# A change to a kernel

A Trainium2 kernel in raw Bass for eight cores. Each change is traced through the code before it is run; then its result is given, and at the end why.

## The inputs

From the reference program:

~~~python
kernel_name = 'mk_recurrent_d1_jaxref_r8_26de62'
~~~

The reference program's inputs, by name, type and shape, before any split over the cores:

~~~text
L0_attn_hidden_states: float32 [2, 1024, 512]
L0_attn_up_w: float32 [128, 512]
L0_attn_gate_w: float32 [128, 512]
L0_attn_local_point: float32 [128]
L0_attn_local_approx_output: float32 [512, 128]
L0_attn_fuse_weight: float32 [512, 128, 6]
L0_attn_discount_factor: float32 [6]
L0_attn_ffn_gate_w: float32 [1248, 512]
L0_attn_ffn_up_w: float32 [1248, 512]
L0_attn_ffn_down_w: float32 [512, 1248]
L0_ffn_gate_t: int32 [1792, 512]
L0_ffn_up_t: int32 [1792, 512]
L0_ffn_down_t: int32 [512, 1792]
L0_ffn_gate_s: float32 [1792]
L0_ffn_up_s: float32 [1792]
L0_ffn_down_s: float32 [512]
~~~

## The kernel

This version passes the check below.

~~~python
import math
from contextlib import ExitStack
import concourse.bass as bass
from concourse import mybir
P = 128
F32 = mybir.dt.float32
F32R = mybir.dt.float32r
F16 = mybir.dt.float16
I32 = mybir.dt.int32
ALU = mybir.AluOpType
ACT = mybir.ActivationFunctionType
CORES = 8
ALL_ROWS = 2048
ROWS = ALL_ROWS // CORES
RT = ROWS // P
H = 512
KT = H // P
S = 128
G = 6
FA, FB = 1792, 1248
JA = FA // P
JB = (FB + P - 1) // P
CW = KT * P
CHUNK = 3 * CW
GATE, UP, DOWN = PARTS = tuple(slice(i * CW, (i + 1) * CW) for i in range(3))
ORDER = "BBABABAABAABABAABAABAAAB"
UNITS = len(ORDER)
NTH = [ORDER[:u].count(ORDER[u]) for u in range(UNITS)]
UNIT_A = [u for u in range(UNITS) if ORDER[u] == "A"]
UNIT_B = [u for u in range(UNITS) if ORDER[u] == "B"]
assert len(UNIT_A) == JA and len(UNIT_B) == JB
RAW = 6
INTS = 4
WD = 4
WB = 4
HB = 3
WARM = 20
SPLIT = 2
TERM_AFTER = {u: n // 2 for n, u in enumerate(UNIT_A) if n % 2 == 0}
FUSE_AFTER = {u: n // 2 for n, u in enumerate(UNIT_A) if n % 2 == 1}
XS = 2.0 ** 11
HALF = H // 2
EPS = 1e-5
KEEP = 2.5
RESULTS = ((0, slice(0, H)), (1, slice(0, HALF)), (1, slice(HALF, H)))
GSC, USC, LP, DISC = 0, JA, 2 * JA, 2 * JA + 1
VEC = 2 * JA + 1 + G
def build(nc, x, wA, wB, wlocal, wfuse, vec, dscale, out):
    with ExitStack() as ctx:
        def sb(name, shape, dt):
            return ctx.enter_context(nc.sbuf_tensor(name, shape, dt))
        def psum(name):
            return ctx.enter_context(nc.psum_tensor(name, [P, 512], F32))
        def sem(name):
            return ctx.enter_context(nc.semaphore(name))
        xrow = sb("xrow", [P, RT, H], F32)
        xn = sb("xn", [P, RT, H], F32)
        res = xn
        xhi = sb("xhi", [P, KT, ROWS], F32R)
        xlo = sb("xlo", [P, KT, ROWS], F32R)
        xhi16 = sb("xhi16", [P, KT, ROWS], F16)
        xlo16 = sb("xlo16", [P, KT, ROWS], F16)
        bn = sb("bn", [P, RT, 6], F32)
        mv = sb("mv", [P, RT, 2], F32)
        negm = sb("negm", [P, 1], F32)
        rstd = sb("rstd", [P, RT], F32)
        eps = sb("eps", [P, 1], F32)
        unused = sb("unused", [P, 2], F32)
        ident = sb("ident", [P, P], F32)
        idle = sb("idle", [P, ROWS], F16)
        raw = sb("raw", [P, RAW, CHUNK], F32)
        wint = sb("wint", [P, INTS, 2 * CW], F16)
        wdown = sb("wdown", [P, WD, CW], F32R)
        whi = sb("whi", [P, WB, CHUNK], F32R)
        wlo = sb("wlo", [P, WB, CHUNK], F32R)
        lraw = sb("lraw", [P, 2 * CW], F32)
        lhi = sb("lhi", [P, 2 * CW], F32R)
        llo = sb("llo", [P, 2 * CW], F32R)
        fraw = sb("fraw", [P, G + 1, H], F32)
        fhi = sb("fhi", [P, G + 1, H], F32R)
        flo = sb("flo", [P, G + 1, H], F32R)
        vecs = sb("vecs", [P, VEC], F32)
        em = sb("em", [P, G], F32)
        euler = sb("euler", [P, G], F32)
        minus = sb("minus", [P, G], F32)
        dsb = sb("dsb", [P, H], F32)
        sg = sb("sg", [P, 2, ROWS], F32)
        h32 = sb("h32", [P, 2, ROWS], F32)
        hhi = sb("hhi", [P, HB, ROWS], F32R)
        hlo = sb("hlo", [P, HB, ROWS], F32R)
        up = sb("up", [P, 2, ROWS], F32)
        delta = sb("delta", [P, ROWS], F32)
        near = sb("near", [P, ROWS], F32)
        thi = sb("thi", [P, G + 1, ROWS], F32R)
        tlo = sb("tlo", [P, G + 1, ROWS], F32R)
        g = lraw[:, :].rearrange("p (i h) -> p i h", i=RT)
        late = sb("late", [P, HALF], F32)
        pair = [(psum(f"gate{i}"), psum(f"up{i}")) for i in range(2)]
        acc_a = [psum(f"acc_a{i}") for i in range(RT)]
        acc_b = [psum(f"acc_b{i}") for i in range(RT)]
        last_bank = pair[1][0]
        s_x = [sem(f"s_x{i}") for i in range(RT)]
        s_vec = sem("s_vec")
        s_ds = sem("s_ds")
        s_local = [sem(f"s_local{i}") for i in range(2)]
        s_fuse = [sem(f"s_fuse{m}") for m in range(G + 1)]
        s_part = [[sem(f"s_part{u}_{p}") for p in range(3)] for u in range(SPLIT)]
        s_raw = [sem(f"s_raw{i}") for i in range(RAW)]
        s_out = [sem(f"s_out{i}") for i in range(RT + 1)]
        s_eps = sem("s_eps")
        s_idle = sem("s_idle")
        s_xhi16 = sem("s_xhi16")
        s_xlo16 = sem("s_xlo16")
        s_scales = sem("s_scales")
        s_zero = sem("s_zero")
        s_id = sem("s_id")
        s_bn = sem("s_bn")
        s_ag = sem("s_ag")
        s_sd = sem("s_sd")
        s_neg = sem("s_neg")
        s_rs = sem("s_rs")
        s_xn = [sem(f"s_xn{i}") for i in range(RT)]
        s_T = sem("s_T")
        s_xhi = sem("s_xhi")
        s_xlo = sem("s_xlo")
        s_lhi = sem("s_lhi")
        s_llo = sem("s_llo")
        s_em = sem("s_em")
        s_pow = sem("s_pow")
        s_fhi = sem("s_fhi")
        s_flo = sem("s_flo")
        s_int = sem("s_int")
        s_wdown = sem("s_wdown")
        s_whi = sem("s_whi")
        s_wlo = sem("s_wlo")
        s_gate = sem("s_gate")
        s_up = sem("s_up")
        s_silu = sem("s_silu")
        s_free = sem("s_free")
        s_hhi = sem("s_hhi")
        s_hlo = sem("s_hlo")
        s_down = sem("s_down")
        s_dve = sem("s_dve")
        s_term = sem("s_term")
        s_ascaled = sem("s_ascaled")
        s_g = sem("s_g")
        s_s = sem("s_s")
        s_res = sem("s_res")
        block = ctx.enter_context(nc.Block())
        def banks(u):
            return pair[(u + 1) % 2]
        def landed(u, part):
            if u < SPLIT:
                return s_part[u][part], 16
            return s_raw[u % RAW], 16 * (u // RAW + (u % RAW >= SPLIT))
        def turned(i):
            return acc_b[i][:, :].rearrange("p (k r) -> p k r", k=KT)
        @block.sync
        def _(sp):
            def source(u):
                n = NTH[u]
                return (wA if ORDER[u] == "A" else wB)[:, n * CHUNK:(n + 1) * CHUNK]
            def target(u):
                to = raw[:, u % RAW, :]
                return to.bitcast(I32) if ORDER[u] == "A" else to
            for i in range(RT):
                sp.dma_start(xrow[:, i, :], x[i * P:(i + 1) * P, :]).then_inc(s_x[i], 16)
            for n in range(2):
                part = slice((1 - n) * CW, (2 - n) * CW)
                sp.dma_start(lraw[:, part], wlocal[:, part]).then_inc(s_local[n], 16)
            for u in range(SPLIT):
                for p, part in enumerate(PARTS):
                    sp.dma_start(target(u)[:, part], source(u)[:, part]).then_inc(s_part[u][p], 16)
            for u in range(SPLIT, UNITS):
                before = u - RAW
                if before >= 0:
                    if ORDER[before] == "A":
                        sp.wait_ge(s_int, NTH[before] + 1)
                        sp.wait_ge(s_wdown, NTH[before] + 1)
                    else:
                        sp.wait_ge(s_wlo, 3 * NTH[before] + 3)
                sp.dma_start(target(u), source(u)).then_inc(s_raw[u % RAW], 16)
                if u in FUSE_AFTER:
                    m = FUSE_AFTER[u]
                    sp.dma_start(fraw[:, m, :], wfuse[:, m * H:(m + 1) * H]).then_inc(s_fuse[m], 16)
            sp.dma_start(dsb[:, :], dscale).then_inc(s_ds, 16)
            for n, (i, cols) in enumerate(RESULTS):
                sp.wait_ge(s_res, n + 1)
                sp.dma_start(out[i * P:(i + 1) * P, cols], res[:, i, cols]).then_inc(s_out[n], 16)
            for n in range(len(RESULTS)):
                sp.wait_ge(s_out[n], 16)
        @block.gpsimd
        def _(pool):
            pool.memset(ident[:, :], 0.0).then_inc(s_zero, 1)
            pool.wait_ge(s_zero, 1)
            pool.affine_select(out=ident[:, :], in_=ident[:, :], compare_op=ALU.not_equal, fill=1.0, base=0,
                               pattern=[[-1, P]], channel_multiplier=1).then_inc(s_id, 1)
            pool.memset(euler[:, :], math.e).then_inc(s_pow, 1)
            pool.wait_ge(s_neg, 1)
            pool.wait_ge(s_rs, 1)
            pool.tensor_scalar(xn[:, 0, :], xrow[:, 0, :], negm[:, 0:1], rstd[:, 0:1], ALU.add, ALU.mult)\
                .then_inc(s_xn[0], 1)
            for n in range(2):
                part = slice((1 - n) * CW, (2 - n) * CW)
                pool.wait_ge(s_local[n], 16)
                pool.tensor_scalar(lhi[:, part], lraw[:, part], 1.0, 1.0, ALU.mult, ALU.mult).then_inc(s_lhi, 1)
            pool.wait_ge(s_vec, 16)
            pool.tensor_scalar(minus[:, :], vecs[:, DISC:DISC + G], -1.0, 1.0, ALU.mult, ALU.mult).then_inc(s_pow, 1)
            pool.wait_ge(s_pow, 2)
            pool.tensor_tensor(minus[:, 1:G], minus[:, 1:G], vecs[:, DISC:DISC + G - 1], ALU.add).then_inc(s_pow, 1)
            pool.wait_ge(s_pow, 3)
            pool.tensor_tensor(em[:, :], euler[:, :], minus[:, :], ALU.pow).then_inc(s_em, 1)
        @block.scalar
        def _(act):
            def integers_down(u):
                a = NTH[u]
                act.wait_ge(*landed(u, 2))
                if a >= WD:
                    act.wait_ge(s_down, UNIT_A[a - WD] + 1)
                act.activation(wdown[:, a % WD, :], raw[:, u % RAW, DOWN].bitcast(I32), ACT.Copy).then_inc(s_wdown, 1)
            def weights_high(u, p):
                b = NTH[u]
                act.wait_ge(*landed(u, p))
                if b >= WB and p == 0:
                    act.wait_ge(s_down, UNIT_B[b - WB] + 1)
                act.activation(whi[:, b % WB, PARTS[p]], raw[:, u % RAW, PARTS[p]], ACT.Copy).then_inc(s_whi, 1)
            def fuse_high(m):
                act.wait_ge(s_fuse[m], 16)
                act.activation(fhi[:, m, :], fraw[:, m, :], ACT.Copy).then_inc(s_fhi, 1)
            act.dma_start(vecs[:, :], vec).then_inc(s_vec, 16)
            act.wait_ge(s_eps, 1)
            act.activation(unused[:, 0:1], eps[:, :], ACT.Sqrt)
            for i in range(RT):
                act.wait_ge(s_ag, i + 1)
                act.activation(rstd[:, i:i + 1], mv[:, i, 1:2], ACT.Sqrt, bias=eps[:, 0:1]).then_inc(s_sd, 1)
                if i == 0:
                    act.activation(negm[:, :], mv[:, 0, 0:1], ACT.Copy, scale=-1.0).then_inc(s_neg, 1)
            for i in range(RT):
                act.wait_ge(s_T, i + 1)
                act.activation(xhi[:, :, i * P:(i + 1) * P], turned(i), ACT.Copy).then_inc(s_xhi, 1)
            act.activation(unused[:, 1:2], eps[:, :], ACT.Silu)
            weights_high(0, 0)
            weights_high(0, 1)
            for i in range(RT):
                act.wait_ge(s_xlo, i + 1)
                act.activation(xhi16[:, :, i * P:(i + 1) * P], turned(i), ACT.Copy, scale=XS).then_inc(s_xhi16, 1)
            weights_high(0, 2)
            for p in range(3):
                weights_high(1, p)
            act.wait_ge(s_scales, 2)
            for u in range(UNITS):
                coming = ORDER[u + 2] if u + 2 < UNITS else None
                act.wait_ge(s_gate, u + 2)
                act.activation(sg[:, u % 2, :], banks(u)[0][:, 0:ROWS], ACT.Silu,
                               scale=vecs[:, GSC + NTH[u]:GSC + NTH[u] + 1] if ORDER[u] == "A" else 1.0).then_inc(s_silu, 1)
                if coming == "B":
                    weights_high(u + 2, 0)
                act.wait_ge(s_free, u + 2)
                if u >= HB:
                    act.wait_ge(s_down, u - HB + 1)
                act.activation(hhi[:, u % HB, :], h32[:, u % 2, :], ACT.Copy).then_inc(s_hhi, 1)
                if coming == "A":
                    integers_down(u + 2)
                if coming == "B":
                    weights_high(u + 2, 1)
                    weights_high(u + 2, 2)
                if u in FUSE_AFTER:
                    fuse_high(FUSE_AFTER[u])
            for i in range(RT):
                act.wait_ge(s_ascaled, i + 1)
                act.activation(g[:, i, :], g[:, i, :], ACT.Silu).then_inc(s_g, 1)
        @block.vector
        def _(dve):
            steps = [0]
            def link(ins):
                steps[0] += 1
                ins.then_inc(s_dve, 1)
                dve.wait_ge(s_dve, steps[0])
            def stats(i):
                dve.wait_ge(s_x[i], 16)
                dve.bn_stats(bn[:, i, :], xrow[:, i, :]).then_inc(s_bn, 1)
            def aggregate(i):
                dve.wait_ge(s_bn, i + 1)
                dve.bn_aggr(mv[:, i, :], bn[:, i, :]).then_inc(s_ag, 1)
            def inverse(i):
                dve.wait_ge(s_sd, i + 1)
                dve.reciprocal(rstd[:, i:i + 1], rstd[:, i:i + 1]).then_inc(s_rs, 1)
            def local_low(n):
                part = slice((1 - n) * CW, (2 - n) * CW)
                dve.wait_ge(s_lhi, n + 1)
                dve.tensor_tensor(llo[:, part], lraw[:, part], lhi[:, part].bitcast(F32), ALU.subtract).then_inc(s_llo, 1)
            def weights_low(u, p):
                b, part = NTH[u], PARTS[p]
                if b >= WB and p == 0:
                    dve.wait_ge(s_down, UNIT_B[b - WB] + 1)
                dve.wait_ge(s_whi, 3 * b + p + 1)
                dve.tensor_tensor(wlo[:, b % WB, part], raw[:, u % RAW, part], whi[:, b % WB, part].bitcast(F32),
                                  ALU.subtract).then_inc(s_wlo, 1)
            def integers(u):
                a = NTH[u]
                dve.wait_ge(*landed(u, 1))
                if a >= INTS:
                    dve.wait_ge(s_up, UNIT_A[a - INTS] + 2)
                dve.tensor_scalar(wint[:, a % INTS, :], raw[:, u % RAW, 0:2 * CW].bitcast(I32), 1.0, None, ALU.mult)\
                    .then_inc(s_int, 1)
            def fuse_low(m):
                dve.wait_ge(s_fhi, m + 1)
                dve.tensor_tensor(flo[:, m, :], fraw[:, m, :], fhi[:, m, :].bitcast(F32), ALU.subtract).then_inc(s_flo, 1)
            def local_out():
                distance, projection = banks(-1)
                dve.wait_ge(s_gate, 1)
                dve.tensor_scalar(delta[:, :], distance[:, 0:ROWS], vecs[:, LP:LP + 1], None, ALU.subtract).then_inc(s_dve, 1)
                dve.wait_ge(s_up, 1)
                dve.tensor_scalar(up[:, 0, :], projection[:, 0:ROWS], 1.0, None, ALU.mult).then_inc(s_free, 1)
                steps[0] += 1
                dve.wait_ge(s_dve, steps[0])
                link(dve.scalar_tensor_tensor(out=near[:, :], in0=delta[:, :], scalar=KEEP, in1=delta[:, :],
                                              op0=ALU.is_le, op1=ALU.mult))
                link(dve.scalar_tensor_tensor(out=near[:, :], in0=delta[:, :], scalar=-KEEP, in1=near[:, :],
                                              op0=ALU.is_ge, op1=ALU.mult))
                dve.wait_ge(s_free, 1)
            def term(m):
                old, new = up[:, (m + 1) % 2, :], up[:, m % 2, :]
                if m:
                    if m == 1:
                        dve.wait_ge(s_em, 1)
                    link(dve.scalar_tensor_tensor(out=new, in0=old, scalar=em[:, m - 1:m], in1=(near if m == 5 else delta)[:, :],
                                                  op0=ALU.mult, op1=ALU.mult))
                link(dve.tensor_scalar(thi[:, m, :], new, 1.0, None, ALU.mult))
                dve.tensor_tensor(tlo[:, m, :], new, thi[:, m, :].bitcast(F32), ALU.subtract).then_inc(s_term, 1)
            dve.memset(idle[:, :], 0.0).then_inc(s_idle, 1)
            dve.memset(eps[:, :], EPS).then_inc(s_eps, 1)
            stats(0)
            aggregate(0)
            stats(1)
            inverse(0)
            aggregate(1)
            inverse(1)
            dve.wait_ge(s_rs, 2)
            dve.tensor_scalar(xn[:, 1, :], xrow[:, 1, :], mv[:, 1, 0:1], rstd[:, 1:2], ALU.subtract, ALU.mult)\
                .then_inc(s_xn[1], 1)
            for i in range(RT):
                rows = slice(i * P, (i + 1) * P)
                dve.wait_ge(s_xhi, i + 1)
                dve.tensor_tensor(xlo[:, :, rows], turned(i), xhi[:, :, rows].bitcast(F32), ALU.subtract).then_inc(s_xlo, 1)
            local_low(0)
            local_low(1)
            weights_low(0, 0)
            weights_low(0, 1)
            dve.wait_ge(s_vec, 16)
            for scales in (slice(GSC, GSC + JA), slice(USC, USC + JA)):
                dve.tensor_scalar(vecs[:, scales], vecs[:, scales], 1.0 / XS, None, ALU.mult).then_inc(s_scales, 1)
            local_out()
            for i in range(RT):
                rows = slice(i * P, (i + 1) * P)
                dve.wait_ge(s_xhi16, i + 1)
                dve.scalar_tensor_tensor(out=xlo16[:, :, rows], in0=turned(i), scalar=XS, in1=xhi16[:, :, rows],
                                         op0=ALU.mult, op1=ALU.subtract).then_inc(s_xlo16, 1)
            weights_low(0, 2)
            for p in range(3):
                weights_low(1, p)
            dve.wait_ge(s_scales, 2)
            for u in range(UNITS):
                coming = ORDER[u + 2] if u + 2 < UNITS else None
                dve.wait_ge(s_up, u + 2)
                dve.wait_ge(s_silu, u + 1)
                dve.scalar_tensor_tensor(out=h32[:, u % 2, :], in0=banks(u)[1][:, 0:ROWS],
                                         scalar=vecs[:, USC + NTH[u]:USC + NTH[u] + 1] if ORDER[u] == "A" else 1.0,
                                         in1=sg[:, u % 2, :], op0=ALU.mult, op1=ALU.mult).then_inc(s_free, 1)
                if coming == "A":
                    integers(u + 2)
                if coming == "B":
                    weights_low(u + 2, 0)
                dve.wait_ge(s_hhi, u + 1)
                dve.tensor_tensor(hlo[:, u % HB, :], h32[:, u % 2, :], hhi[:, u % HB, :].bitcast(F32), ALU.subtract)\
                    .then_inc(s_hlo, 1)
                if coming == "B":
                    weights_low(u + 2, 1)
                    weights_low(u + 2, 2)
                if u in TERM_AFTER:
                    term(TERM_AFTER[u])
                if u in FUSE_AFTER:
                    fuse_low(FUSE_AFTER[u])
            dve.wait_ge(s_ds, 16)
            dve.wait_ge(s_down, UNIT_A[-1] + 1)
            for i in range(RT):
                dve.tensor_tensor(g[:, i, :], acc_a[i][:, :], dsb[:, :], ALU.mult).then_inc(s_ascaled, 1)
            def scaled(dst, part, i, cols):
                link(dve.tensor_tensor(dst, part, g[:, i, cols], ALU.mult))
            dve.wait_ge(s_g, RT)
            for n, (i, cols) in enumerate(RESULTS):
                if n < 2:
                    dve.wait_ge(s_s, n + 1)
                scaled(res[:, i, cols], acc_b[i][:, cols], i, cols)
                whole = dve.tensor_tensor(res[:, i, cols], res[:, i, cols], xrow[:, i, cols], ALU.add)
                if n < 2:
                    whole.then_inc(s_res, 1)
                else:
                    link(whole)
                    dve.wait_ge(s_s, n + 1)
                    scaled(late[:, :], last_bank[:, 0:HALF], i, cols)
                    dve.tensor_tensor(res[:, i, cols], res[:, i, cols], late[:, :], ALU.add).then_inc(s_res, 1)
        @block.tensor
        def _(pe):
            def keep_warm(n):
                for _ in range(n):
                    pe.matmul(pair[1][0][:, 0:ROWS], idle[:, 0:P], idle[:, :], start=True, stop=True)
            def times(bank, w, rows, first=False, final=False):
                for k in range(KT):
                    ins = pe.matmul(bank[:, 0:ROWS], w[:, k * P:(k + 1) * P], rows[:, k, :],
                                    start=(first and k == 0), stop=(final and k == KT - 1))
                return ins
            def local():
                distance, projection = banks(-1)
                far, near_by = slice(CW, 2 * CW), slice(0, CW)
                pe.wait_ge(s_xhi, RT)
                pe.wait_ge(s_lhi, 1)
                times(distance, lhi[:, far], xhi, first=True)
                pe.wait_ge(s_lhi, 2)
                times(projection, lhi[:, near_by], xhi, first=True)
                pe.wait_ge(s_llo, 1)
                times(distance, llo[:, far], xhi)
                pe.wait_ge(s_xlo, RT)
                times(distance, lhi[:, far], xlo, final=True).then_inc(s_gate, 1)
                times(projection, lhi[:, near_by], xlo)
                pe.wait_ge(s_llo, 2)
                times(projection, llo[:, near_by], xhi, final=True).then_inc(s_up, 1)
            def gate_up(u):
                n = NTH[u]
                if u >= 1:
                    pe.wait_ge(s_free, u)
                gate, up_bank = banks(u)
                if ORDER[u] == "A":
                    w = wint[:, n % INTS, :]
                    pe.wait_ge(s_int, n + 1)
                    if n == 0:
                        pe.wait_ge(s_xlo16, RT)
                    times(gate, w[:, GATE], xhi16, first=True)
                    times(gate, w[:, GATE], xlo16, final=True).then_inc(s_gate, 1)
                    times(up_bank, w[:, UP], xhi16, first=True)
                    times(up_bank, w[:, UP], xlo16, final=True).then_inc(s_up, 1)
                else:
                    hi, lo = whi[:, n % WB, :], wlo[:, n % WB, :]
                    pe.wait_ge(s_wlo, 3 * n + 1)
                    times(gate, hi[:, GATE], xhi, first=True)
                    times(gate, hi[:, GATE], xlo)
                    times(gate, lo[:, GATE], xhi, final=True).then_inc(s_gate, 1)
                    pe.wait_ge(s_wlo, 3 * n + 2)
                    times(up_bank, hi[:, UP], xhi, first=True)
                    times(up_bank, hi[:, UP], xlo)
                    times(up_bank, lo[:, UP], xhi, final=True).then_inc(s_up, 1)
            def down_passes(u):
                n = NTH[u]
                if ORDER[u] == "A":
                    wd = wdown[:, n % WD, :]
                    return [(hhi, wd), (hlo, wd)]
                wd = whi[:, n % WB, DOWN]
                return [(hhi, wd), (hlo, wd), (hhi, wlo[:, n % WB, DOWN])]
            def down(u):
                n = NTH[u]
                pe.wait_ge(s_hlo, u + 1)
                if ORDER[u] == "A":
                    pe.wait_ge(s_wdown, n + 1)
                    acc, last = acc_a, n == JA - 1
                else:
                    pe.wait_ge(s_wlo, 3 * n + 3)
                    if n == 0:
                        pe.wait_ge(s_xlo16, RT)
                    acc, last = acc_b, False
                passes = down_passes(u)
                for i in range(RT):
                    for p, (h, w) in enumerate(passes):
                        ins = pe.matmul(acc[i][:, :], h[:, u % HB, i * P:(i + 1) * P], w,
                                        start=(n == 0 and p == 0), stop=(last and p == len(passes) - 1))
                ins.then_inc(s_down, 1)
            def taylor_and_last_down(bank, i, cols, start):
                rows, u = slice(i * P, (i + 1) * P), UNITS - 1
                for m in range(G + 1):
                    for p, (a, w) in enumerate(((thi, fhi), (tlo, fhi), (thi, flo))):
                        pe.matmul(bank, a[:, m, rows], w[:, m, cols], start=(start and m == 0 and p == 0), stop=False)
                pe.wait_ge(s_hlo, UNITS)
                passes = down_passes(u)
                for p, (h, w) in enumerate(passes):
                    ins = pe.matmul(bank, h[:, u % HB, rows], w[:, cols], start=False, stop=(p == len(passes) - 1))
                ins.then_inc(s_s, 1)
            pe.wait_ge(s_idle, 1)
            keep_warm(WARM)
            pe.wait_ge(s_id, 1)
            for i in range(RT):
                pe.wait_ge(s_xn[i], 1)
                for k in range(KT):
                    ins = pe.transpose(acc_b[i][:, k * P:(k + 1) * P], xn[:, i, k * P:(k + 1) * P], ident[:, :])
                ins.then_inc(s_T, 1)
            local()
            for u in range(UNITS):
                gate_up(u)
                if u >= 2:
                    down(u - 2)
            down(UNITS - 2)
            pe.wait_ge(s_wlo, 3 * JB)
            pe.wait_ge(s_term, G + 1)
            pe.wait_ge(s_flo, G + 1)
            for n, (i, cols) in enumerate(RESULTS):
                if n == 2:
                    pe.wait_ge(s_free, UNITS)
                taylor_and_last_down(last_bank[:, 0:HALF] if n == 2 else acc_b[i][:, cols], i, cols, n == 2)
def kernel(**inputs):
    import numpy as np
    import concourse.bacc as bacc
    from concourse.bass_utils import run_bass_kernel_spmd as run
    def pad_tiles(w, tiles):
        return np.concatenate([w, np.zeros((tiles * P - w.shape[0], w.shape[1]), w.dtype)])
    def first(w, tiles):
        return pad_tiles(w, tiles).reshape(tiles, P, KT, P).transpose(3, 0, 2, 1).reshape(P, tiles, CW)
    def second(w, tiles):
        return pad_tiles(w.T, tiles).reshape(tiles, P, H).transpose(1, 0, 2)
    def chunks(gate, up, down, tiles):
        return np.stack([first(gate, tiles), first(up, tiles), second(down, tiles)], axis=2).reshape(P, tiles * CHUNK)
    a = {k: np.asarray(v) for k, v in inputs.items()}
    shared = {
        "wA": chunks(a["L0_ffn_gate_t"], a["L0_ffn_up_t"], a["L0_ffn_down_t"], JA),
        "wB": chunks(a["L0_attn_ffn_gate_w"], a["L0_attn_ffn_up_w"], a["L0_attn_ffn_down_w"], JB),
        "wlocal": np.concatenate([first(a["L0_attn_up_w"], 1)[:, 0], first(a["L0_attn_gate_w"], 1)[:, 0]], axis=1),
        "wfuse": np.concatenate([a["L0_attn_local_approx_output"].T[:, None], a["L0_attn_fuse_weight"].transpose(1, 2, 0)],
                                axis=1).reshape(P, (G + 1) * H),
        "vec": np.concatenate([a["L0_ffn_gate_s"].reshape(JA, P).T, a["L0_ffn_up_s"].reshape(JA, P).T,
                               a["L0_attn_local_point"].reshape(P, 1),
                               np.broadcast_to(a["L0_attn_discount_factor"], (P, G))], axis=1),
        "dscale": np.broadcast_to(a["L0_ffn_down_s"], (P, H)),
    }
    shared = {k: np.ascontiguousarray(v) for k, v in shared.items()}
    rows = a["L0_attn_hidden_states"].reshape(CORES, ROWS, H)
    maps = [{"x": np.ascontiguousarray(rows[c]), **shared} for c in range(CORES)]
    nc = bacc.Bacc("TRN2", target_bir_lowering=False, num_devices=CORES)
    order = ("x", "wA", "wB", "wlocal", "wfuse", "vec", "dscale")
    args = [nc.dram_tensor(f"in_{k}", maps[0][k].shape, mybir.dt.from_np(maps[0][k].dtype), kind="ExternalInput").ap()
            for k in order]
    out = nc.dram_tensor("out", (ROWS, H), F32, kind="ExternalOutput").ap()
    build(nc, *args, out)
    r = run(nc, [{f"in_{k}": v for k, v in m.items()} for m in maps], core_ids=list(range(CORES)))
    return np.concatenate([r.results[c]["out"] for c in range(CORES)]).reshape(2, ALL_ROWS // 2, H)
~~~

## The check

Each version is built for the chip and then run in the instruction-level simulator with its race detector on. The run must end, and the outputs must be finite and agree with the reference within bounds. A version can fail by a data race, a semaphore race, a deadlock, NaN or inf, wrong values, a read of memory that it has not written, or a refusal by the build. The simulator fills memory that was never written with NaN and refuses most reads of bytes that still belong to an earlier tile. The race detector takes semaphore waits and drains, with what follows from them, as order. Queue order serves between TensorE's matmuls and transposes, except in the row-tile case below; on another engine it does not order a compute instruction's write after an earlier compute instruction's read, whatever the distance. It also counts as data races, when nothing orders them, two engines on one PSUM bank and 32-partition quadrant, reads included; two matmuls from different row tiles of one tiling mode into one bank and quadrant; and two Pool instructions in which different Q7 cores both read or both write the same 16 partitions, the cores being counted from each operand's start partition. A wait on an engine's compute instruction covers its earlier compute instructions. Most reads of SBUF or PSUM bytes last written under another tensor's name are refused, padding included.

## Change 1, to the kernel above

~~~diff
--- before.py
+++ after.py
@@ -23,7 +23,7 @@
 CW = KT * P
 CHUNK = 3 * CW
 GATE, UP, DOWN = PARTS = tuple(slice(i * CW, (i + 1) * CW) for i in range(3))
-ORDER = "BBABABAABAABABAABAABAAAB"
+ORDER = "BBBABAABAABAABABAABAAAAB"
 UNITS = len(ORDER)
 NTH = [ORDER[:u].count(ORDER[u]) for u in range(UNITS)]
 UNIT_A = [u for u in range(UNITS) if ORDER[u] == "A"]
@@ -34,10 +34,12 @@
 WD = 4
 WB = 4
 HB = 3
-WARM = 20
-SPLIT = 2
+WARM = 24
+FILL = 2
+SPLIT = 3
 TERM_AFTER = {u: n // 2 for n, u in enumerate(UNIT_A) if n % 2 == 0}
 FUSE_AFTER = {u: n // 2 for n, u in enumerate(UNIT_A) if n % 2 == 1}
+LOCAL_PARTS = (slice(CW, CW + CW // 2), slice(CW + CW // 2, 2 * CW), slice(0, CW))
 XS = 2.0 ** 11
 HALF = H // 2
 EPS = 1e-5
@@ -96,13 +98,14 @@
         g = lraw[:, :].rearrange("p (i h) -> p i h", i=RT)
         late = sb("late", [P, HALF], F32)
         pair = [(psum(f"gate{i}"), psum(f"up{i}")) for i in range(2)]
-        acc_a = [psum(f"acc_a{i}") for i in range(RT)]
-        acc_b = [psum(f"acc_b{i}") for i in range(RT)]
+        turned = ctx.enter_context(nc.psum_tensor("turned", [P, KT, 512], F32))
+        acc_a = [turned[:, i, :] for i in range(RT)]
+        acc_b = [turned[:, RT + i, :] for i in range(RT)]
         last_bank = pair[1][0]
         s_x = [sem(f"s_x{i}") for i in range(RT)]
         s_vec = sem("s_vec")
         s_ds = sem("s_ds")
-        s_local = [sem(f"s_local{i}") for i in range(2)]
+        s_local = [sem(f"s_local{i}") for i in range(3)]
         s_fuse = [sem(f"s_fuse{m}") for m in range(G + 1)]
         s_part = [[sem(f"s_part{u}_{p}") for p in range(3)] for u in range(SPLIT)]
         s_raw = [sem(f"s_raw{i}") for i in range(RAW)]
@@ -121,7 +124,8 @@
         s_rs = sem("s_rs")
         s_xn = [sem(f"s_xn{i}") for i in range(RT)]
         s_T = sem("s_T")
-        s_xhi = sem("s_xhi")
+        s_xhi_act = sem("s_xhi_act")
+        s_xhi_dve = sem("s_xhi_dve")
         s_xlo = sem("s_xlo")
         s_lhi = sem("s_lhi")
         s_llo = sem("s_llo")
@@ -131,8 +135,8 @@
         s_flo = sem("s_flo")
         s_int = sem("s_int")
         s_wdown = sem("s_wdown")
-        s_whi = sem("s_whi")
-        s_wlo = sem("s_wlo")
+        s_whi = [sem(f"s_whi{p}") for p in range(3)]
+        s_wlo = [sem(f"s_wlo{p}") for p in range(3)]
         s_gate = sem("s_gate")
         s_up = sem("s_up")
         s_silu = sem("s_silu")
@@ -153,8 +157,8 @@
             if u < SPLIT:
                 return s_part[u][part], 16
             return s_raw[u % RAW], 16 * (u // RAW + (u % RAW >= SPLIT))
-        def turned(i):
-            return acc_b[i][:, :].rearrange("p (k r) -> p k r", k=KT)
+        def both(n):
+            return slice(2 * n, 2 * n + 2)
         @block.sync
         def _(sp):
             def source(u):
@@ -165,12 +169,12 @@
                 return to.bitcast(I32) if ORDER[u] == "A" else to
             for i in range(RT):
                 sp.dma_start(xrow[:, i, :], x[i * P:(i + 1) * P, :]).then_inc(s_x[i], 16)
-            for n in range(2):
-                part = slice((1 - n) * CW, (2 - n) * CW)
+            for n, part in enumerate(LOCAL_PARTS):
                 sp.dma_start(lraw[:, part], wlocal[:, part]).then_inc(s_local[n], 16)
-            for u in range(SPLIT):
-                for p, part in enumerate(PARTS):
-                    sp.dma_start(target(u)[:, part], source(u)[:, part]).then_inc(s_part[u][p], 16)
+            for u, p in ((0, 0), (0, 1), (1, 0), (1, 1), (0, 2), (2, 0), (2, 1), (1, 2), (2, 2)):
+                sp.dma_start(target(u)[:, PARTS[p]], source(u)[:, PARTS[p]]).then_inc(s_part[u][p], 16)
+                if u == 0 and p == 1:
+                    sp.dma_start(vecs[:, :], vec).then_inc(s_vec, 16)
             for u in range(SPLIT, UNITS):
                 before = u - RAW
                 if before >= 0:
@@ -178,7 +182,8 @@
                         sp.wait_ge(s_int, NTH[before] + 1)
                         sp.wait_ge(s_wdown, NTH[before] + 1)
                     else:
-                        sp.wait_ge(s_wlo, 3 * NTH[before] + 3)
+                        for p in range(3):
+                            sp.wait_ge(s_wlo[p], NTH[before] + 1)
                 sp.dma_start(target(u), source(u)).then_inc(s_raw[u % RAW], 16)
                 if u in FUSE_AFTER:
                     m = FUSE_AFTER[u]
@@ -200,8 +205,7 @@
             pool.wait_ge(s_rs, 1)
             pool.tensor_scalar(xn[:, 0, :], xrow[:, 0, :], negm[:, 0:1], rstd[:, 0:1], ALU.add, ALU.mult)\
                 .then_inc(s_xn[0], 1)
-            for n in range(2):
-                part = slice((1 - n) * CW, (2 - n) * CW)
+            for n, part in enumerate(LOCAL_PARTS):
                 pool.wait_ge(s_local[n], 16)
                 pool.tensor_scalar(lhi[:, part], lraw[:, part], 1.0, 1.0, ALU.mult, ALU.mult).then_inc(s_lhi, 1)
             pool.wait_ge(s_vec, 16)
@@ -223,11 +227,10 @@
                 act.wait_ge(*landed(u, p))
                 if b >= WB and p == 0:
                     act.wait_ge(s_down, UNIT_B[b - WB] + 1)
-                act.activation(whi[:, b % WB, PARTS[p]], raw[:, u % RAW, PARTS[p]], ACT.Copy).then_inc(s_whi, 1)
+                act.activation(whi[:, b % WB, PARTS[p]], raw[:, u % RAW, PARTS[p]], ACT.Copy).then_inc(s_whi[p], 1)
             def fuse_high(m):
                 act.wait_ge(s_fuse[m], 16)
                 act.activation(fhi[:, m, :], fraw[:, m, :], ACT.Copy).then_inc(s_fhi, 1)
-            act.dma_start(vecs[:, :], vec).then_inc(s_vec, 16)
             act.wait_ge(s_eps, 1)
             act.activation(unused[:, 0:1], eps[:, :], ACT.Sqrt)
             for i in range(RT):
@@ -235,21 +238,21 @@
                 act.activation(rstd[:, i:i + 1], mv[:, i, 1:2], ACT.Sqrt, bias=eps[:, 0:1]).then_inc(s_sd, 1)
                 if i == 0:
                     act.activation(negm[:, :], mv[:, 0, 0:1], ACT.Copy, scale=-1.0).then_inc(s_neg, 1)
-            for i in range(RT):
-                act.wait_ge(s_T, i + 1)
-                act.activation(xhi[:, :, i * P:(i + 1) * P], turned(i), ACT.Copy).then_inc(s_xhi, 1)
+            for k in (0, 2):
+                act.wait_ge(s_T, k + 1)
+                act.activation(xhi[:, k, :], turned[:, k, 0:ROWS], ACT.Copy).then_inc(s_xhi_act, 1)
             act.activation(unused[:, 1:2], eps[:, :], ACT.Silu)
             weights_high(0, 0)
             weights_high(0, 1)
-            for i in range(RT):
-                act.wait_ge(s_xlo, i + 1)
-                act.activation(xhi16[:, :, i * P:(i + 1) * P], turned(i), ACT.Copy, scale=XS).then_inc(s_xhi16, 1)
-            weights_high(0, 2)
-            for p in range(3):
-                weights_high(1, p)
-            act.wait_ge(s_scales, 2)
+            for n in range(2):
+                act.wait_ge(s_xlo, n + 1)
+                act.activation(xhi16[:, both(n), :], turned[:, both(n), 0:ROWS], ACT.Copy, scale=XS).then_inc(s_xhi16, 1)
+            weights_high(1, 0)
+            weights_high(1, 1)
             for u in range(UNITS):
                 coming = ORDER[u + 2] if u + 2 < UNITS else None
+                if u == UNIT_A[0]:
+                    act.wait_ge(s_scales, 2)
                 act.wait_ge(s_gate, u + 2)
                 act.activation(sg[:, u % 2, :], banks(u)[0][:, 0:ROWS], ACT.Silu,
                                scale=vecs[:, GSC + NTH[u]:GSC + NTH[u] + 1] if ORDER[u] == "A" else 1.0).then_inc(s_silu, 1)
@@ -259,6 +262,9 @@
                 if u >= HB:
                     act.wait_ge(s_down, u - HB + 1)
                 act.activation(hhi[:, u % HB, :], h32[:, u % 2, :], ACT.Copy).then_inc(s_hhi, 1)
+                if u == 0:
+                    weights_high(0, 2)
+                    weights_high(1, 2)
                 if coming == "A":
                     integers_down(u + 2)
                 if coming == "B":
@@ -285,17 +291,16 @@
             def inverse(i):
                 dve.wait_ge(s_sd, i + 1)
                 dve.reciprocal(rstd[:, i:i + 1], rstd[:, i:i + 1]).then_inc(s_rs, 1)
-            def local_low(n):
-                part = slice((1 - n) * CW, (2 - n) * CW)
-                dve.wait_ge(s_lhi, n + 1)
+            def local_low(part, halves):
+                dve.wait_ge(s_lhi, halves)
                 dve.tensor_tensor(llo[:, part], lraw[:, part], lhi[:, part].bitcast(F32), ALU.subtract).then_inc(s_llo, 1)
             def weights_low(u, p):
                 b, part = NTH[u], PARTS[p]
                 if b >= WB and p == 0:
                     dve.wait_ge(s_down, UNIT_B[b - WB] + 1)
-                dve.wait_ge(s_whi, 3 * b + p + 1)
+                dve.wait_ge(s_whi[p], b + 1)
                 dve.tensor_tensor(wlo[:, b % WB, part], raw[:, u % RAW, part], whi[:, b % WB, part].bitcast(F32),
-                                  ALU.subtract).then_inc(s_wlo, 1)
+                                  ALU.subtract).then_inc(s_wlo[p], 1)
             def integers(u):
                 a = NTH[u]
                 dve.wait_ge(*landed(u, 1))
@@ -308,17 +313,19 @@
                 dve.tensor_tensor(flo[:, m, :], fraw[:, m, :], fhi[:, m, :].bitcast(F32), ALU.subtract).then_inc(s_flo, 1)
             def local_out():
                 distance, projection = banks(-1)
+                dve.wait_ge(s_vec, 16)
                 dve.wait_ge(s_gate, 1)
                 dve.tensor_scalar(delta[:, :], distance[:, 0:ROWS], vecs[:, LP:LP + 1], None, ALU.subtract).then_inc(s_dve, 1)
                 dve.wait_ge(s_up, 1)
                 dve.tensor_scalar(up[:, 0, :], projection[:, 0:ROWS], 1.0, None, ALU.mult).then_inc(s_free, 1)
                 steps[0] += 1
                 dve.wait_ge(s_dve, steps[0])
+                dve.wait_ge(s_free, 1)
+            def nearby():
                 link(dve.scalar_tensor_tensor(out=near[:, :], in0=delta[:, :], scalar=KEEP, in1=delta[:, :],
                                               op0=ALU.is_le, op1=ALU.mult))
                 link(dve.scalar_tensor_tensor(out=near[:, :], in0=delta[:, :], scalar=-KEEP, in1=near[:, :],
                                               op0=ALU.is_ge, op1=ALU.mult))
-                dve.wait_ge(s_free, 1)
             def term(m):
                 old, new = up[:, (m + 1) % 2, :], up[:, m % 2, :]
                 if m:
@@ -337,28 +344,28 @@
             aggregate(1)
             inverse(1)
             dve.wait_ge(s_rs, 2)
-            dve.tensor_scalar(xn[:, 1, :], xrow[:, 1, :], mv[:, 1, 0:1], rstd[:, 1:2], ALU.subtract, ALU.mult)\
-                .then_inc(s_xn[1], 1)
-            for i in range(RT):
-                rows = slice(i * P, (i + 1) * P)
-                dve.wait_ge(s_xhi, i + 1)
-                dve.tensor_tensor(xlo[:, :, rows], turned(i), xhi[:, :, rows].bitcast(F32), ALU.subtract).then_inc(s_xlo, 1)
-            local_low(0)
-            local_low(1)
+            for n in range(2):
+                cols = slice(n * HALF, (n + 1) * HALF)
+                dve.tensor_scalar(xn[:, 1, cols], xrow[:, 1, cols], mv[:, 1, 0:1], rstd[:, 1:2], ALU.subtract, ALU.mult)\
+                    .then_inc(s_xn[1], 1)
+            for k in (1, 3):
+                dve.wait_ge(s_T, k + 1)
+                dve.tensor_scalar(xhi[:, k, :], turned[:, k, 0:ROWS], 1.0, None, ALU.mult).then_inc(s_xhi_dve, 1)
+            for n in range(2):
+                dve.wait_ge(s_xhi_act, n + 1)
+                dve.wait_ge(s_xhi_dve, n + 1)
+                dve.tensor_tensor(xlo[:, both(n), :], turned[:, both(n), 0:ROWS], xhi[:, both(n), :].bitcast(F32), ALU.subtract)\
+                    .then_inc(s_xlo, 1)
+            local_low(slice(CW, 2 * CW), 2)
+            local_low(slice(0, CW), 3)
             weights_low(0, 0)
             weights_low(0, 1)
+            local_out()
+            weights_low(1, 0)
+            weights_low(1, 1)
             dve.wait_ge(s_vec, 16)
             for scales in (slice(GSC, GSC + JA), slice(USC, USC + JA)):
                 dve.tensor_scalar(vecs[:, scales], vecs[:, scales], 1.0 / XS, None, ALU.mult).then_inc(s_scales, 1)
-            local_out()
-            for i in range(RT):
-                rows = slice(i * P, (i + 1) * P)
-                dve.wait_ge(s_xhi16, i + 1)
-                dve.scalar_tensor_tensor(out=xlo16[:, :, rows], in0=turned(i), scalar=XS, in1=xhi16[:, :, rows],
-                                         op0=ALU.mult, op1=ALU.subtract).then_inc(s_xlo16, 1)
-            weights_low(0, 2)
-            for p in range(3):
-                weights_low(1, p)
             dve.wait_ge(s_scales, 2)
             for u in range(UNITS):
                 coming = ORDER[u + 2] if u + 2 < UNITS else None
@@ -374,9 +381,19 @@
                 dve.wait_ge(s_hhi, u + 1)
                 dve.tensor_tensor(hlo[:, u % HB, :], h32[:, u % 2, :], hhi[:, u % HB, :].bitcast(F32), ALU.subtract)\
                     .then_inc(s_hlo, 1)
+                if u == 0:
+                    weights_low(0, 2)
+                    weights_low(1, 2)
                 if coming == "B":
                     weights_low(u + 2, 1)
                     weights_low(u + 2, 2)
+                if u == 0:
+                    for n in range(2):
+                        dve.wait_ge(s_xhi16, n + 1)
+                        dve.scalar_tensor_tensor(out=xlo16[:, both(n), :], in0=turned[:, both(n), 0:ROWS], scalar=XS,
+                                                 in1=xhi16[:, both(n), :], op0=ALU.mult, op1=ALU.subtract).then_inc(s_xlo16, 1)
+                if u == 2:
+                    nearby()
                 if u in TERM_AFTER:
                     term(TERM_AFTER[u])
                 if u in FUSE_AFTER:
@@ -410,42 +427,57 @@
                     ins = pe.matmul(bank[:, 0:ROWS], w[:, k * P:(k + 1) * P], rows[:, k, :],
                                     start=(first and k == 0), stop=(final and k == KT - 1))
                 return ins
-            def local():
+            def some(bank, w, rows, k, first=False, final=False):
+                return pe.matmul(bank[:, 0:ROWS], w[:, k * P:(k + 1) * P], rows[:, k, :], start=first, stop=final)
+            def local_and_first():
                 distance, projection = banks(-1)
+                gate, up_bank = banks(0)
                 far, near_by = slice(CW, 2 * CW), slice(0, CW)
-                pe.wait_ge(s_xhi, RT)
-                pe.wait_ge(s_lhi, 1)
-                times(distance, lhi[:, far], xhi, first=True)
-                pe.wait_ge(s_lhi, 2)
+                for k in range(KT):
+                    pe.wait_ge(s_lhi, k // 2 + 1)
+                    pe.wait_ge(s_xhi_dve if k % 2 else s_xhi_act, k // 2 + 1)
+                    some(distance, lhi[:, far], xhi, k, first=(k == 0))
+                keep_warm(FILL)
+                pe.wait_ge(s_lhi, 3)
                 times(projection, lhi[:, near_by], xhi, first=True)
+                for k in range(KT):
+                    pe.wait_ge(s_xlo, k // 2 + 1)
+                    some(distance, lhi[:, far], xlo, k)
+                times(projection, lhi[:, near_by], xlo)
                 pe.wait_ge(s_llo, 1)
-                times(distance, llo[:, far], xhi)
-                pe.wait_ge(s_xlo, RT)
-                times(distance, lhi[:, far], xlo, final=True).then_inc(s_gate, 1)
-                times(projection, lhi[:, near_by], xlo)
+                times(distance, llo[:, far], xhi, final=True).then_inc(s_gate, 1)
+                pe.wait_ge(s_whi[0], 1)
+                times(gate, whi[:, 0, GATE], xhi, first=True)
                 pe.wait_ge(s_llo, 2)
                 times(projection, llo[:, near_by], xhi, final=True).then_inc(s_up, 1)
+                pe.wait_ge(s_whi[1], 1)
+                times(up_bank, whi[:, 0, UP], xhi, first=True)
+                times(gate, whi[:, 0, GATE], xlo)
+                pe.wait_ge(s_wlo[0], 1)
+                times(gate, wlo[:, 0, GATE], xhi, final=True).then_inc(s_gate, 1)
+                times(up_bank, whi[:, 0, UP], xlo)
+                pe.wait_ge(s_wlo[1], 1)
+                times(up_bank, wlo[:, 0, UP], xhi, final=True).then_inc(s_up, 1)
             def gate_up(u):
                 n = NTH[u]
-                if u >= 1:
-                    pe.wait_ge(s_free, u)
+                pe.wait_ge(s_free, u)
                 gate, up_bank = banks(u)
                 if ORDER[u] == "A":
                     w = wint[:, n % INTS, :]
                     pe.wait_ge(s_int, n + 1)
                     if n == 0:
-                        pe.wait_ge(s_xlo16, RT)
+                        pe.wait_ge(s_xlo16, 2)
                     times(gate, w[:, GATE], xhi16, first=True)
                     times(gate, w[:, GATE], xlo16, final=True).then_inc(s_gate, 1)
                     times(up_bank, w[:, UP], xhi16, first=True)
                     times(up_bank, w[:, UP], xlo16, final=True).then_inc(s_up, 1)
                 else:
                     hi, lo = whi[:, n % WB, :], wlo[:, n % WB, :]
-                    pe.wait_ge(s_wlo, 3 * n + 1)
+                    pe.wait_ge(s_wlo[0], n + 1)
                     times(gate, hi[:, GATE], xhi, first=True)
                     times(gate, hi[:, GATE], xlo)
                     times(gate, lo[:, GATE], xhi, final=True).then_inc(s_gate, 1)
-                    pe.wait_ge(s_wlo, 3 * n + 2)
+                    pe.wait_ge(s_wlo[1], n + 1)
                     times(up_bank, hi[:, UP], xhi, first=True)
                     times(up_bank, hi[:, UP], xlo)
                     times(up_bank, lo[:, UP], xhi, final=True).then_inc(s_up, 1)
@@ -463,9 +495,9 @@
                     pe.wait_ge(s_wdown, n + 1)
                     acc, last = acc_a, n == JA - 1
                 else:
-                    pe.wait_ge(s_wlo, 3 * n + 3)
+                    pe.wait_ge(s_wlo[2], n + 1)
                     if n == 0:
-                        pe.wait_ge(s_xlo16, RT)
+                        pe.wait_ge(s_xlo16, 2)
                     acc, last = acc_b, False
                 passes = down_passes(u)
                 for i in range(RT):
@@ -486,18 +518,20 @@
             pe.wait_ge(s_idle, 1)
             keep_warm(WARM)
             pe.wait_ge(s_id, 1)
-            for i in range(RT):
-                pe.wait_ge(s_xn[i], 1)
-                for k in range(KT):
-                    ins = pe.transpose(acc_b[i][:, k * P:(k + 1) * P], xn[:, i, k * P:(k + 1) * P], ident[:, :])
-                ins.then_inc(s_T, 1)
-            local()
-            for u in range(UNITS):
+            pe.wait_ge(s_xn[0], 1)
+            for k in range(KT):
+                pe.transpose(turned[:, k, 0:P], xn[:, 0, k * P:(k + 1) * P], ident[:, :])
+            for k in range(KT):
+                pe.wait_ge(s_xn[1], k // 2 + 1)
+                pe.transpose(turned[:, k, P:2 * P], xn[:, 1, k * P:(k + 1) * P], ident[:, :]).then_inc(s_T, 1)
+            keep_warm(FILL)
+            local_and_first()
+            for u in range(1, UNITS):
                 gate_up(u)
                 if u >= 2:
                     down(u - 2)
             down(UNITS - 2)
-            pe.wait_ge(s_wlo, 3 * JB)
+            pe.wait_ge(s_wlo[2], JB)
             pe.wait_ge(s_term, G + 1)
             pe.wait_ge(s_flo, G + 1)
             for n, (i, cols) in enumerate(RESULTS):
~~~

### Trace

1. Hunks in order.
- ORDER becomes `BBBABAABAABAABABAABAAAAB`, WARM 24, new FILL 2, SPLIT 3, new LOCAL_PARTS.
- PSUM: one tensor `turned` [P, 4, 512] replaces four accumulators; acc_a are its banks 0 and 1, acc_b banks 2 and 3.
- s_local grows to 3; s_xhi splits into s_xhi_act and s_xhi_dve; s_whi and s_wlo become one semaphore per part.
- SP: new part order, vec DMA moved here, slot-reuse waits by part.
- Pool: three local parts.
- ACT: xhi for k = 0, 2; xhi16 by bank pair; part-2 splits moved into u == 0; s_scales wait at the first A.
- DVE: xn row tile 1 in halves, xhi for k = 1, 3, xlo by pair, local_out earlier, xlo16 inside u == 0, `nearby` at u == 2.
- PE: transposes by bank, keep_warm fills, local work interleaved with unit 0, loop from u = 1.

2. ORDER counts. B sits at 0, 1, 2, 4, 7, 10, 13, 15, 18, 23: ten, and JB = ceil(1248/128) = 10. A sits at 3, 5, 6, 8, 9, 11, 12, 14, 16, 17, 19, 20, 21, 22: fourteen = JA. TERM_AFTER gives m = 0..6 at 3, 6, 9, 12, 16, 19, 21; FUSE_AFTER gives 5, 8, 11, 14, 17, 20, 22. Seven each, so s_term and s_flo reach G + 1.

3. PSUM space and names. `pair` takes 4 banks and `turned` 4 * 2 KiB = 4 banks: 8 of 8. acc_b[1] is `turned[:, 3, :]`, a [P, 512] view in one bank. The old function `turned(i)` has no remaining caller.

4. DMA landing. For u = 3, `16 * (u // RAW + (u % RAW >= SPLIT))` is 16, the first on s_raw[3]. u = 6: 16, first on s_raw[0]. u = 8: 16, first on s_raw[2]. u = 9: 32. Units 0..2 use nine s_part semaphores, all nine pairs listed. No A is below SPLIT, so the integer wait on `landed(u, 1)` covers the whole chunk. Reissue on one s_raw comes only after the previous unit's consumers signalled: u = 9 waits s_int >= 1 and s_wdown >= 1, which themselves waited for landing.

5. Does splitting s_wlo break its counts? Part-2 order on both ACT and DVE is units 0, 1, 2 in iteration 0, then 4 at u = 2. Part 0: 0, 1, then 2 in iteration 0. Part 1 likewise. Each semaphore follows b, so `s_whi[p] >= b + 1` names the right instruction. SP at u = 6 waits all three s_wlo at 1; each DVE subtraction waited on ACT's read, so slot 0 is free of both readers.

6. Transposes. Pool writes xn[:, 0]; DVE writes columns 0:256 then 256:512 of xn[:, 1], each raising s_xn[1]. PE waits `k // 2 + 1`: k = 0, 1 need 256 columns, k = 2, 3 all 512. s_T is raised by the row-1 transpose of bank k, and the row-0 one is earlier on PE, where the Trainium skill (TensorE: Matmul & The Clock Gate) states that matmuls complete in program order. s_T >= k + 1 therefore covers all 256 columns of bank k, while PE goes on in bank k + 1.

7. Could ACT and DVE meet in one bank of `turned`? ACT reads bank 0 then 2; DVE reads 1 then 3. DVE's xlo n = 0 (banks 0, 1) waits s_xhi_act >= 1, so ACT has left bank 0 and may only be in bank 2. xlo n = 1 waits s_xhi_act >= 2. ACT's xhi16 n = 0 waits s_xlo >= 1 while DVE may be in 2, 3; n = 1 waits s_xlo >= 2. DVE's xlo16 n waits s_xhi16 >= n + 1. At each moment the two engines hold different banks. The two-bank operand is allowed: the Trainium skill (Advanced Engine Details and Errata) says one instruction may read several PSUM banks. Shapes are [P, 2, 256] on both sides.

8. When does PE reuse these banks? down(0), after gate_up(2), writes acc_b and waits `s_xlo16 >= 2`; that implies both xhi16 reads and all earlier DVE reads. acc_a is first written by down(3), later on PE. Each bank begins with start=True. No reader is left.

9. Local parts. CW = 512: parts are columns 512:768, 768:1024, 0:512. PE's distance pass at k waits s_lhi >= k // 2 + 1: k = 0, 1 use 512:768, k = 2, 3 use 768:1024. xhi waits: k = 0 act 1, k = 1 dve 1, k = 2 act 2, k = 3 dve 2. Projection waits s_lhi >= 3. llo far waits for 2, near for 3, and PE takes s_llo 1 and 2 to match.

10. Unit 0 interleaving. distance and projection are pair[0]; unit 0's gate and up are pair[1]. keep_warm writes pair[1][0]; does the FILL burst harm an open group? Distance is open in pair[0][0], another bank, and unit 0's gate opens later with first=True. The four groups lie in four banks, so no start clears another's bits. s_gate gets 1 from distance and 2 from unit 0; s_up likewise. gate_up(1) rewrites pair[0] after s_free >= 1, raised by the projection copy, with the distance read earlier on DVE. whi[:, 0] is read after s_whi[0] and s_whi[1], wlo after s_wlo[0] and s_wlo[1].

11. Deadlock question at start. PE needs s_whi[0] >= 1 before it can raise s_up 1; ACT issues weights_high(0, 0) before xhi16, needing only xhi and a DMA. DVE reaches local_out after weights_low(0, 0) and (0, 1), which need only ACT. gate_up(1) needs s_wlo[0] and s_wlo[1] at 2, after local_out; ACT's weights_high(1, p) needs only a DMA and xhi16, hence s_xlo >= 2, already issued. Iteration 0 of DVE needs s_up >= 2 and s_silu >= 1, then ACT's hhi and splits, whose own needs are s_free >= 2 and DMAs. xlo16 is issued there, and nothing before it depends on down(0). No cycle.

12. Middle and late trips. u = 5 on ACT: weights_high(7), b = 4, waits s_down >= 1. ACT's hhi at u = 3 waits s_down >= 1 too, from down(0). In the run of four A's, integers_down(22), a = 13, is issued at u = 20 and waits s_down >= UNIT_A[9] + 1 = 18; down(17) follows gate_up(19). integers(22) waits s_up >= 19. SP at u = 23 waits for unit 17: s_int and s_wdown at 10. All are reached.

13. vecs. SP's DMA raises s_vec once; DVE waits on it in local_out before reading LP, and Pool keeps its wait. The in-place scaling touches columns 0:28; LP is 28 and DISC starts at 29. ACT first reads a scale at u = 3 after `s_scales >= 2`; DVE waits before its loop. B units use 1.0.

14. nearby. delta is complete through `s_dve >= 1`; both ops are linked. near is first used by term(5) at u = 19. term(0) at u = 3 reads up[:, 0], covered by the s_free wait in local_out.

15. h32 reuse at u = 2: DVE's hlo(0) read precedes h32(1); ACT's hhi(1) waited s_free >= 3 and DVE waited s_hhi >= 2, which closes the write after read.

16. Tail. s_wlo[2] >= 10 covers unit 23. The last A is 22, so acc_a is finished at s_down >= 23; DVE then reads banks 0, 1 while PE works in 2, 3. last_bank is pair[1][0], last used by unit 22 and released by s_free >= 24.

17. Weighing: no count, bank or order failed. The riskiest new access is the alternation of ACT and DVE over `turned` with accumulators beneath it; the s_xhi_act, s_xlo and s_xhi16 waits and `pe.wait_ge(s_xlo16, 2)` close it. The forecast is that the version passes.

Verdict before the run: it passes the check (chance of passing: 90 in 100).

### Result

The version passed the check.

## Why change 1 passed

A near version failed with a data race:

~~~text
RaceCondition: Single-core race (core 0)
WRITE(raw) without proper synchronization with prior op READ(raw) which is DVE instruction #30, but this WRITE is only synchronized with DVE instructions through #29. The current op is SDMA packets on HWDGE queue of SP (qSPDynamicHW) engines 0,1,2,3,4,5,6,7,8,9,10,11,12,13,14,15 (#19 on engine 0).
Prior Instruction I-494 : DVE TensorTensor wait:S[s_whi2]>=1 out=[dt.float32r@wlo_set+1024:[[6144, 128], [1, 512]]] in=[dt.float32@raw_set+1024:[[9216, 128], [1, 512]], dt.float32@whi_set+1024:[[6144, 128], [1, 512]]] op=AluOpType.subtract  update:S[s_wlo2]++1
[cut]
~~~

From that version to this one:

~~~diff
--- before.py
+++ after.py
@@ -263,4 +263,7 @@
                     act.wait_ge(s_down, u - HB + 1)
                 act.activation(hhi[:, u % HB, :], h32[:, u % 2, :], ACT.Copy).then_inc(s_hhi, 1)
+                if u == 0:
+                    weights_high(0, 2)
+                    weights_high(1, 2)
                 if coming == "A":
                     integers_down(u + 2)
@@ -268,7 +271,4 @@
                     weights_high(u + 2, 1)
                     weights_high(u + 2, 2)
-                if u == 0:
-                    weights_high(0, 2)
-                    weights_high(1, 2)
                 if u in FUSE_AFTER:
                     fuse_high(FUSE_AFTER[u])
@@ -382,15 +382,15 @@
                 dve.tensor_tensor(hlo[:, u % HB, :], h32[:, u % 2, :], hhi[:, u % HB, :].bitcast(F32), ALU.subtract)\
                     .then_inc(s_hlo, 1)
+                if u == 0:
+                    weights_low(0, 2)
+                    weights_low(1, 2)
                 if coming == "B":
                     weights_low(u + 2, 1)
                     weights_low(u + 2, 2)
                 if u == 0:
-                    weights_low(0, 2)
                     for n in range(2):
                         dve.wait_ge(s_xhi16, n + 1)
                         dve.scalar_tensor_tensor(out=xlo16[:, both(n), :], in0=turned[:, both(n), 0:ROWS], scalar=XS,
                                                  in1=xhi16[:, both(n), :], op0=ALU.mult, op1=ALU.subtract).then_inc(s_xlo16, 1)
-                if u == 1:
-                    weights_low(1, 2)
                 if u == 2:
                     nearby()
~~~

The easiest place to break was the per-part count. `s_whi[p]` and `s_wlo[p]` do not name a unit, so `wait_ge(s_wlo[2], NTH[before] + 1)` is right only if part-2 splits run in unit order. Here ACT runs `weights_high(0, 2)`, `weights_high(1, 2)`, then `weights_high(u + 2, 2)` for unit 2, and DVE runs the matching `weights_low` calls in the same order. Count 1 is therefore unit 0's. SP waits for it before loading unit 6 into raw slot 0.

The near version put both ACT splits and DVE's `weights_low(0, 2)` after unit 2's, and `weights_low(1, 2)` in iteration 1. Unit 2's subtraction then raised `s_wlo2` to 1, so SP's wait passed without unit 0's read. The message fits: the DVE TensorTensor waits `S[s_whi2]>=1`, which is b = 0, and reads `raw_set+1024`, the DOWN part of slot 0. It is instruction #30, and the write is ordered only through #29. Counting DVE's instructions from its first memset gives `weights_low(2, 2)` as the 29th and `weights_low(0, 2)` as the 30th. The rule comes from the code's counts and the message: a wait on a count that an engine's compute instructions raise covers that engine's compute instructions up to the one that supplies the count. On ACT's side the wrong order did no such harm: DVE's `weights_low(2, 2)`, which came first there, waits `s_whi[2] >= 3`, so all three ACT splits were finished before unit 0's `weights_low` read `whi` slot 0.

On a chip. No chip run of this version is shown, and a pass in the simulator leaves that open.

The trace in hindsight. The forecast was right. Step 5 decided it: "Part-2 order on both ACT and DVE is units 0, 1, 2 in iteration 0" is exactly what the near version lacked. Recounted and holding: ten B and fourteen A units, the landing values 16 and 32, `s_down` at 18 and `s_up` at 19 for unit 22, and `s_free` at 24 for `last_bank`. Step 17 ranked the ACT and DVE alternation over `turned` as riskiest, while the near run broke at step 5's count. The pass settles, for the simulator, the bank questions of steps 7 and 8 and the deadlock question of step 11. No step rested on left-out lines.

To carry over. When one semaphore counts a part of several units and waits use `b + 1`, check that every engine raising it handles that part in unit order, above all where calls for early units are deferred past a prefetch of a later one.
